# A change to a kernel

A Trainium2 kernel in raw Bass. Each change is traced through the code before it is run; then its result is given, and at the end why.

## The inputs

The reference program's inputs, by name, type and shape:

~~~text
L0_attn_x: float32 [16, 512, 128]
L0_attn_norm1_w: float32 [128]
L0_attn_in_proj_w: float32 [548, 128]
L0_attn_conv_w: float32 [288, 4]
L0_attn_conv_b: float32 [288]
L0_attn_A_log: float32 [4, 16]
L0_attn_dt_bias: float32 [4]
L0_attn_D: float32 [4]
L0_attn_out_proj_w: float32 [128, 256]
L0_attn_norm2_w: float32 [128]
L0_attn_gate_w: float32 [352, 128]
L0_attn_up_w: float32 [352, 128]
L0_attn_down_w: float32 [128, 352]
L0_ffn_weight_q: int8 [128, 128]
L0_ffn_weight_scale: float32 [128]
L0_ffn_bias: float32 [128]
~~~

## The kernel

This version passes the check below. Parts that the changes do not touch are left out, as marked.

~~~python
from contextlib import ExitStack
import numpy as np
import concourse.bass as bass
from concourse import mybir
ALU = mybir.AluOpType
ACT = mybir.ActivationFunctionType
AX = mybir.AxisListType
F32 = mybir.dt.float32
BF16 = mybir.dt.bfloat16
I8 = mybir.dt.int8
I32 = mybir.dt.int32
P = 128
NB, SEQ = 16, 512
BP = 2
PAIRS = NB // BP
T = BP * SEQ
NT = T // P
CB = SEQ // P
NH, DH, NS = 4, 64, 16
DI = NH * DH
NF = 352
FT = [128, 128, 96]
SUB = 32
NSUB = P // SUB
TAPS = 4
BCW = T // 4
# ... lines 27 to 30 left out
SEM_DMA = 16
C_CW, C_CB, C_BCW, C_BCB, C_D, C_DTB, C_ALOG, C_N1, C_N2 = 0, 8, 10, 14, 15, 17, 18, 19, 20
N_COLS = 21
R_ID, R_ONES, R_MASK, R_ALOG, R_WS, R_BIAS, R_SEL = 0, 1, 2, 3, 4, 5, 6
N_ROWS = 7
HL = P // BP
MID, OWN, NR = 4, 20, 24
def reused(engine, sem, n):
    if not (isinstance(n, int) and n == 0):
        engine.wait_ge(sem, n)
def build(nc, x, w_in, w_rep, w_gu, w_out, w_down, w_q, cols, rows, out):
    x_t = x.rearrange("b (c p) d -> (b c) p d", p=P)
    out_t = out.rearrange("b (c p) d -> (b c) p d", p=P)
    with ExitStack() as ctx:
# ... lines 45 to 52 left out
        wgu = sb("wgu", [P, 2, NF])
        wo = sb("wo", [P, 2, P])
        wd = sb("wd", [P, 3, P])
        wq8 = sb("wq8", [P, P // 4], I32)
        wq = sb("wq", [P, P], BF16)
        col = sb("col", [P, N_COLS])
        row = sb("row", [P, N_ROWS, P])
# ... lines 60 to 69 left out
        xa = sb("xa", [P, NT, P])
        xf = sb("xf", [P, NT, P])
# ... lines 72 to 82 left out
        xqT = sb("xqT", [P, 2, T], BF16)
# ... lines 84 to 115 left out
        hnT = sb("hnT", [P, T])
        sg = sb("sg", [P, T])
        ff = sb("ff", [P, 3, T])
        g = sb("g", [P, NT, P])
        res = sb("res", [P, NT, P])
        W0 = ps("W0", [P, T])
        W1 = ps("W1", [P, T])
        W2 = ps("W2", [P, T])
        X = ps("X", [P, SEQ])
        Xc = X[:, 0:DH * (CB - 1)].rearrange("p (d j) -> p d j", j=CB - 1)
        Y = ps("Y", [P, SEQ])
# ... lines 127 to 146 left out
        (keT_mm, keT_ready, g_mm, gs_ready, within_mm, ku_mm, state, o_mm, skip_added, yg_ready, out_mm, h_ready,
         h_sq, h_rstd, hn_ready, hnT_mm, hnT_ready, gu_mm, gsilu, ff_ready, down_mm,
         gq_mm, g_scaled, g_wscaled, g_bias, g_ready, s_ready, sg_done, part_ready, res_ready) = sems(
# ... lines 150 to 152 left out
        ident = row[:, R_ID, :]
        first_loads = [(col[:], cols), (row[:, 0:R_SEL], rows[:, 0:R_SEL]), (win[:], w_in), (wrep[:], w_rep), (wq8[:], w_q)]
        later_loads = [(row[:, R_SEL:], rows[:, R_SEL:]), (wgu[:], w_gu), (wo[:], w_out), (wd[:], w_down)]
        FIRST = SEM_DMA * len(first_loads)
        LATER = SEM_DMA * len(later_loads)
        POOL_SET_FIRST = 9
        def c(k, n=1):
# ... lines 160 to 165 stand in the diff
                stage(k, k % 2)
        def has_cur(k):
            return not isinstance(k, int) or k >= 0
        def has_next(k):
            return not isinstance(k, int) or k + 1 < PAIRS
        def has_norm(k):
            return not isinstance(k, int) or k + 2 < PAIRS
        def has_load(k):
            return not isinstance(k, int) or k + 3 < PAIRS
        def chunks(a):
            return a.rearrange("p (c t) -> p c t", t=P) if len(a.shape) == 2 else a.rearrange("p b (c t) -> p (b c) t", t=P)
        @block.sync
        def _(sp_):
            def tokens(t, q, first=0, n=NT):
                return t[bass.ds(q * NT + first, n)].rearrange("c p d -> p c d")
# ... lines 181 to 193 left out
            def stage(k, par):
                n = k + 1
                if has_cur(k):
                    reused(sp_, res_ready, 2 * k)
                    sp_.dma_start(xf[:], tokens(x_t, k)).then_inc(xf_in, SEM_DMA)
                if has_next(k):
                    sp_.wait_ge(rx_ready, n + 1)
                    lanes(rt, rx, lambda a, phase: a, rt_in)
                    sp_.wait_ge(k_parts, n + 1)
                    lanes(kc, kk, lambda a, phase: a[:, 1 - phase].rearrange("p (c t) -> p c t", t=P), kc_in)
                    sp_.wait_ge(q_parts, n + 1)
                    lanes(qf, qq, lambda a, phase: a[:, phase].rearrange("p (c t) -> p c t", t=P), qf_in)
                if has_load(k):
# ... lines 207 to 216 stand in the diff
            nc.gpsimd.memset(mhalf[:], -0.5).then_inc(pool_set, 1)
            nc.gpsimd.memset(eps[:, 0, :], 1e-5).then_inc(pool_set, 1)
            nc.gpsimd.memset(eps[:, 1, :], 1e-6).then_inc(pool_set, 1)
            nc.gpsimd.memset(hx[:, :, P:], float(np.sqrt(P * 1e-6))).then_inc(pool_set, 1)
# ... lines 221 to 225 left out
            def norm_factors(m):
                pool.wait_ge(mean_var, NT * (m + 1))
                TT(st[:, 0, :], mv[:, :, 1], eps[:, 0, :], ALU.add).then_inc(rstd_t, 1)
                pool.wait_ge(rstd_t, m + 1)
                TT(st[:, 1, :], st[:, 0, :], mhalf[:], ALU.pow).then_inc(rstd, 1)
                pool.wait_ge(rstd, m + 1)
                TT(st[:, 2, :], st[:, 1, :], st[:, 1, :], ALU.mult).then_inc(r1_t, 1)
                pool.wait_ge(r1_t, 3 * m + 1)
                TT(st[:, 3, :], st[:, 2, :], mv[:, :, 1], ALU.mult).then_inc(r1_t, 1)
                pool.wait_ge(r1_t, 3 * m + 2)
                TT(st[:, 3, :], st[:, 3, :], eps[:, 1, :], ALU.add).then_inc(r1_t, 1)
                pool.wait_ge(r1_t, 3 * m + 3)
                TT(st[:, 4, :], st[:, 3, :], mhalf[:], ALU.pow).then_inc(r1, 1)
            def factors_of_h(k, b):
# ... lines 240 to 245 stand in the diff
                n = k + 1
                if not has_cur(k):
                    norm_factors(k + 2)
                if has_next(k):
                    pool.wait_ge(big_ready, n + 1)
                    reused(pool, q_c, n)
# ... lines 252 to 254 left out
                    TT(ekq[:, 0].rearrange(sub, t=SUB), big[:, :, 0:P].rearrange(sub, t=SUB), own, ALU.subtract).then_inc(own_diff, 1)
                    TT(ekq[:, 1].rearrange(sub, t=SUB), own, big[:, :, 1:].rearrange(sub, t=SUB), ALU.subtract).then_inc(own_diff, 1)
# ... lines 257 to 259 left out
                    TT(mid_to_end, mids.unsqueeze(3).broadcast_to([P, CB, NSUB, NSUB]),
                       ends.unsqueeze(2).broadcast_to([P, CB, NSUB, NSUB]), ALU.subtract).then_inc(block_diff, 1)
                    TT(rx[:, :, 0:MID], big[:, :, 0:1].broadcast_to([P, CB, NSUB]), ends, ALU.subtract).then_inc(block_diff, 1)
                    pool.wait_ge(block_diff, 4 * n + 2)
                    TT(rx[:, :, OWN:], starts, mids, ALU.subtract).then_inc(block_diff, 1)
# ... lines 265 to 270 stand in the diff
                if has_next(k):
                    blocks = "p c (k t) -> p c k t"
                    pool.wait_ge(rt_in, LANES_IN * (n + 1))
                    pool.wait_ge(kc_in, LANES_IN * (n + 1))
                    reused(pool, keT_mm, 2 * n)
                    to_end = rt[:, :, MID + NSUB - 1:OWN:NSUB].unsqueeze(3).broadcast_to([P, NT, NSUB, SUB])
                    TT(ke[:].rearrange(blocks, t=SUB), kc[:].rearrange(blocks, t=SUB), to_end, ALU.mult).then_inc(ke_ready, 1)
# ... lines 278 to 280 left out
                    TT(q0b, qf[:].rearrange(blocks, t=SUB), rt[:, :, OWN:].unsqueeze(3).broadcast_to([P, NT, NSUB, SUB]), ALU.mult).then_inc(qa_ready, 1)
                    pool.wait_ge(qa_ready, n + 1)
                    reused(pool, g_mm, 2 * NH * n)
                    for i in range(NSUB - 1):
                        later = rt[:, :, MID + NSUB * i + i:MID + NSUB * i + NSUB - 1]
                        TT(qc[:, :, i, SUB * (i + 1):].rearrange(blocks, t=SUB), q0b[:, :, i + 1:, :],
                           later.unsqueeze(3).broadcast_to([P, NT, NSUB - 1 - i, SUB]), ALU.mult).then_inc(qc_ready, 1)
                    pool.wait_ge(qc_ready, 3 * (n + 1))
# ... lines 289 to 308 stand in the diff
                        TT(res[:, cc], g[:, cc], xf[:, cc], ALU.add).then_inc(res_ready, 1)
            stages(stage)
        @block.tensor
        def _(pe):
            mm, transpose = nc.tensor.matmul, nc.tensor.transpose
            def project_sequence(W, w, par, b):
                return mm(W[:, SEQ * b:SEQ * b + SEQ], w, xrT[:, par, b, TAPS - 1:], start=True, stop=True)
            def project(W, w, par, sem):
                for b in range(BP):
                    i_ = project_sequence(W, w, par, b)
                i_.then_inc(sem, 1)
            def spread_bc(W, sel, which):
                for j in range(4):
                    b, half = divmod(j, 2)
                    i_ = mm(W[HL * b:HL * b + HL, SEQ * half + BCW * which:SEQ * half + BCW * which + BCW],
                            sel[32 * j:32 * j + 32, :], bcn[32 * j:32 * j + 32, :], start=True, stop=True)
                i_.then_inc(rep_mm, 1)
            def front_tokens(m, W):
                pe.wait_ge(xr_ready, m + 1)
                for b in range(BP):
                    for j in range(CB * b, CB * b + CB):
                        i_ = transpose(W[:, P * j:P * j + P], xr[:, j, :], ident)
                    i_.then_inc(xrT_mm, 1)
            def front_bc(m, par):
                for j in range(4):
# ... lines 334 to 336 left out
                    i_ = mm(Y[32 * j:32 * j + 32, 0:BCW + TAPS - 1], win[:, 2 * DI:2 * DI + 2 * NS],
                            xrT[:, par, b, t0:t0 + BCW + TAPS - 1], start=True, stop=True)
                i_.then_inc(bc_mm, 1)
            def front_dt(m, par):
                for b in range(BP):
                    i_ = mm(X[HL * b:HL * b + HL, :], wrep[:], xrT[:, par, b, TAPS - 1:], start=True, stop=True)
                i_.then_inc(dt_mm, 1)
            def u_to_tokens(half, n, par, W):
                for j in range(CB):
                    for c_ in range(2):
                        t0 = (half * CB + j) * P
                        i_ = transpose(W[:, DI * j + P * c_:DI * j + P * c_ + P], u[:, par, c_, t0:t0 + P], ident)
                i_.then_inc(uT_mm, 1)
            def keys_to_tokens(k, b):
                for j in range(CB - 1):
                    i_ = transpose(Y[:, P * j:P * j + P], ke[:, CB * b + j, :], ident)
                i_.then_inc(keT_mm, 1)
            def scores(k, b, c_):
                W = (W1, W2)[c_]
                last = [None, None]
                for j in range(CB):
                    for i in range(NSUB):
                        s0 = SUB * i
                        for e in range(2):
                            r = slice(32 * (2 * c_ + e), 32 * (2 * c_ + e) + 32)
                            last[e] = mm(W[s0:s0 + SUB, SEQ * e + P * j + s0:SEQ * e + P * j + P],
                                         kc[r, CB * b + j, s0:s0 + SUB], qc[r, CB * b + j, i, s0:], start=True, stop=True)
                last[0].then_inc(g_mm, 1)
                last[1].then_inc(g_mm, 1)
            def state_terms(k, b):
                pe.wait_ge(keT_ready, 2 * k + b + 1)
                pe.wait_ge(uT_ready, 2 * k + 2)
                reused(pe, state, 2 * k + b)
                for j in range(CB - 1):
                    for hh in range(NH):
                        i_ = mm(Xc[32 * hh:32 * hh + 32, :, j],
                                keT[:, j, 32 * hh:32 * hh + 32], uT[:, CB * b + j, DH * hh:DH * hh + DH],
                                start=True, stop=True)
                i_.then_inc(ku_mm, 1)
            def outputs_within(k, b, c_):
                if b:
                    pe.wait_ge(skip_added, 4 * k + c_ + 1)
                pe.wait_ge(gs_ready, NH * (2 * k + b) + 2 * c_ + 2)
                for j in range(CB):
                    for e in range(2):
                        hh = 2 * c_ + e
                        i_ = mm(W0[DH * e:DH * e + DH, SEQ * c_ + P * j:SEQ * c_ + P * j + P],
                                uT[:, CB * b + j, DH * hh:DH * hh + DH], gs[:, hh, P * j:P * j + P], start=(j == 0),
                                stop=(j == 0), skip_group_check=True)
                i_.then_inc(within_mm, 1)
            def outputs_from_state(k, b):
                pe.wait_ge(q0_ready, k + 1)
                pe.wait_ge(state, 2 * k + b + 1)
                for j in range(1, CB):
                    for e in range(2):
                        for c_ in range(2):
                            r = slice(32 * (2 * c_ + e), 32 * (2 * c_ + e) + 32)
                            i_ = mm(W0[DH * e:DH * e + DH, SEQ * c_ + P * j:SEQ * c_ + P * j + P], sbd[r, :, j - 1],
                                    q0[r, CB * b + j, :], start=False, stop=True, skip_group_check=True)
                i_.then_inc(o_mm, 2)
            def output_projection(k, par, b):
                W = (Y, W0)[b]
                for j in range(CB):
                    for c_ in range(2):
# ... lines 401 to 411 stand in the diff
                w = FT[f]
                return mm(W[0:w, SEQ * b:SEQ * b + SEQ], wgu[:, which, P * f:P * f + w], hnT[:, SEQ * b:SEQ * b + SEQ],
                          start=True, stop=True)
            def gate_up(k, W, which, f):
                for b in range(BP):
                    if which == 0 and f == 0:
                        pe.wait_ge(hnT_ready, 2 * k + b + 1)
                    i_ = gate_up_sequence(k, W, which, f, b)
                i_.then_inc(gu_mm, 1)
            def normalised_to_features(k, W, b):
                pe.wait_ge(hn_ready, 2 * k + b + 1)
                for j in range(CB):
                    i_ = transpose(W[:, P * j:P * j + P], hn[:, CB * b + j, :], ident)
                i_.then_inc(hnT_mm, 1)
            def down(k, b):
                for j in range(CB * b, CB * b + CB):
                    for f in range(3):
                        w = FT[f]
# ... lines 430 to 458 stand in the diff
            pe.wait_ge(ones_set, 1)
            keep_busy(W0[:, 0:SEQ], 9)
            pe.wait_ge(scaled_first, 2)
            pe.wait_ge(act_set, 6)
            pe.wait_ge(pool_set, POOL_SET_FIRST)
            def z_last(n, par, b, W):
                mm(W, win[:, P:DI], xrT[:, par, b, TAPS - 1:], start=True, stop=True).then_inc(z_mm, 1)
# ... lines 466 to 469 left out
            def sum_squares(n):
                pe.wait_ge(bc_sq, n + 1)
                mm(Y[:, 0:BCW], row[:, R_ONES, :], bcs[:], start=True, stop=True).then_inc(ss_mm, 1)
            def quantised_to_features(n):
                pe.wait_ge(xq_ready, n + 1)
                pe.wait_ge(ss_ln, 4 * n + 1)
                for j in range(NT):
                    i_ = transpose(Yb[:, P * j:P * j + P], xq[:, j, :], identb[:])
                i_.then_inc(xqT_mm, 1)
# ... lines 479 to 482 left out
            def first_stage():
# ... lines 484 to 508 left out
                keys_to_tokens(0, 0)
                pe.wait_ge(uT_ready, 1)
                parts_in_place(0)
                scores(0, 0, 0)
            def stage(k, par):
                n, nxt = k + 1, 1 - par
                has_n = has_next(k)
# ... lines 516 to 530 stand in the diff
                reused(pe, s_ready, 2 * k)
                outputs_within(k, 0, 0)
# ... lines 533 to 545 stand in the diff
                outputs_within(k, 1, 1)
                pe.wait_ge(keT_ready, 2 * k + 2)
# ... lines 548 to 562 stand in the diff
                pe.wait_ge(yg_ready, 4 * k + 4)
                output_projection(k, par, 1)
                pe.wait_ge(q_c, n + 1)
                project(W2, win[:, 0:P], nxt, z_mm)
                pe.wait_ge(h_ready, 2 * k + 2)
                normalised_to_features(k, W0[:, 0:SEQ], 0)
                pe.wait_ge(state, 2 * k + 2)
# ... lines 570 to 577 left out
                pe.wait_ge(gsilu, 3 * k + 1)
# ... lines 579 to 581 left out
                pe.wait_ge(ff_ready, 3 * k + 1)
                gate_up(k, W2, 1, 1)
                pe.wait_ge(gsilu, 3 * k + 2)
                gate_up(k, W0, 0, 2)
                quantised_branch(k, par, 1)
                pe.wait_ge(ff_ready, 3 * k + 2)
                gate_up(k, W2, 1, 2)
# ... lines 589 to 594 stand in the diff
                pe.wait_ge(u_ready, 2 * n + 2)
# ... lines 596 to 601 stand in the diff
                    front_dt(k + 2, par)
                parts_in_place(n)
                pe.wait_ge(uT_ready, 2 * n + 2)
                pe.wait_ge(gsilu, 3 * k + 3)
                down(k, 0)
                scores(n, 0, 0)
                down(k, 1)
            stages(stage)
        @block.scalar
        def _(act):
            A = nc.scalar.activation
# ... lines 613 to 620 left out
            def evacuate_keys(k, b):
                act.wait_ge(keT_mm, 2 * k + b + 1)
                reused(act, ku_mm, 2 * k + b)
                A(keT[:], chunks(Y[:, 0:P * (CB - 1)]), ACT.Copy).then_inc(keT_ready, 1)
            def evacuate_u(n, half, W):
                act.wait_ge(uT_mm, 2 * n + half + 1)
                A(uT[:, CB * half:CB * half + CB, :], W[:].rearrange("p (c d) -> p c d", d=DI), ACT.Copy).then_inc(uT_ready, 1)
            def squares(k, b):
                act.wait_ge(h_ready, 2 * k + b + 1)
                for j in range(CB * b, CB * b + CB):
                    A(hnx[:, j, :], hx[:, j, :], ACT.Square, accum_out=hst[:, 0, j:j + 1]).then_inc(h_sq, 1)
            def evacuate_hnT(k, W, b):
                act.wait_ge(hnT_mm, 2 * k + b + 1)
                A(hnT[:, SEQ * b:SEQ * b + SEQ], W, ACT.Copy).then_inc(hnT_ready, 1)
# ... lines 635 to 643 stand in the diff
                A(ekq[:], ekq[:], ACT.Exp, scale=0.5).then_inc(own_exp, 1)
            def block_decays(n):
                act.wait_ge(block_diff, 4 * (n + 1))
                A(rx[:], rx[:], ACT.Exp, scale=0.5).then_inc(rx_ready, 1)
            def chunk_decays(n):
                act.wait_ge(rt_in, LANES_IN * (n + 1))
                reused(act, state, 2 * n)
                over = rt[:, :, NSUB - 1].rearrange("p (b j) -> p b j", j=CB)[:, :, 1:CB - 1]
                A(rho[:, :, :, 1:], over.unsqueeze(2).broadcast_to([P, BP, DH, CB - 2]), ACT.Copy).then_inc(rho_ready, 1)
# ... lines 653 to 701 left out
            def half_angles(n):
                act.preload_act_table_set("trig_and_small")
                act.wait_ge(atan_in, n + 1)
                A(sr[:], sr[:], ACT.Arctan).then_inc(atan, 1)
# ... lines 706 to 729 left out
            def first_stage():
# ... lines 731 to 754 left out
                for b in range(BP):
                    silu_z_last(0, b, W0[:, SEQ * b:SEQ * b + SEQ])
                evacuate_u(0, 0, W1)
# ... lines 758 to 768 stand in the diff
                    norms_of_bc(n)
                    evacuate_quantised(n, nxt)
                evacuate_keys(k, 1)
                if has_n:
                    own_decays(n)
                    block_decays(n)
                    half_angles(n)
# ... lines 776 to 801 stand in the diff
                evacuate_hnT(k, W0[:, 0:SEQ], 0)
                silu_z(n, W2)
                evacuate_hnT(k, W0[:, SEQ:T], 1)
                gate(0)
                silu_z_last(n, 0, X[:])
                silu_z_last(n, 1, Y[:])
# ... lines 808 to 814 left out
                scale_quantised(k, par, 1)
                place_own_queries(n)
                evacuate_keys(n, 0)
                silu_u(n, nxt, 1)
                if has_norm(k):
                    front_tokens(k + 2, par, W0)
                evacuate_u(n, 0, W1)
# ... lines 822 to 832 stand in the diff
            V = nc.vector
            def token_stats(m):
                dve.wait_ge(xa_in, SEM_DMA * (m + 1))
                reused(dve, mean_var, NT * m)
                for j in range(NT):
                    V.bn_stats(bst[:, j, :], xa[:, j, :]).then_inc(stats, 1)
                reused(dve, r1, m)
# ... lines 840 to 870 left out
            def convolve(n, par, c_, W, taps=range(TAPS - 1)):
                dve.wait_ge(u_tap, 2 * n + c_ + 1)
                for i in taps:
# ... lines 874 to 877 left out
                    V.scalar_tensor_tensor(uv, W[:].rearrange("p (b t) -> p b t", b=BP)[:, :, 0:SEQ - sh],
                                           c(C_CW + TAPS * c_ + i), uv, ALU.mult, ALU.add).then_inc(u_conv, 1)
            mask2 = row[:, R_MASK, :].unsqueeze(1).broadcast_to([P, 2 * CB, P])
            def mask_scores(k, b, c_):
                if b or not isinstance(k, int) or k > 0:
                    dve.wait_ge(within_mm, 4 * k + 2 * b - 1 + c_)
                dve.wait_ge(g_mm, NH * (2 * k + b) + 2 * c_ + 2)
                V.tensor_tensor(gs[:, 2 * c_:2 * c_ + 2, :].rearrange("p e (c t) -> p (e c) t", t=P),
                                chunks((W1, W2)[c_][:]), mask2, ALU.mult).then_inc(gs_ready, 2)
            def advance_state(k, b):
                dve.wait_ge(ku_mm, 2 * k + b + 1)
                dve.wait_ge(rho_ready, k + 1)
                reused(dve, o_mm, 2 * (2 * k + b))
# ... lines 891 to 899 stand in the diff
            def gate_outputs(k, par, b):
                tt = slice(SEQ * b, SEQ * b + SEQ)
                for c_ in range(2):
                    if b == 0:
                        dve.wait_ge(sz_ready, 3 * k + 2 * c_ + 1)
                    dve.wait_ge(skip_added, 2 * (2 * k + b) + c_ + 1)
                    V.tensor_tensor(u[:, par, c_, tt], u[:, par, c_, tt], sz[:, c_, tt], ALU.mult).then_inc(yg_ready, 1)
            def add_mixer(k, par, b):
                cc = slice(CB * b, CB * b + CB)
                dve.wait_ge(out_mm, 2 * k + b + 1)
                if b == 0:
                    reused(dve, sg_done, 2 * k)
                V.tensor_tensor(h[:, cc], chunks((Y[:], W0[:, 0:SEQ])[b]), xn[:, par, cc], ALU.add).then_inc(h_ready, 1)
            def add_down(k, b):
                cc = slice(CB * b, CB * b + CB)
# ... lines 915 to 921 left out
            def rms_normalise_h(k, b):
                dve.wait_ge(h_rstd, 2 * k + b + 1)
                cc = slice(CB * b, CB * b + CB)
                V.tensor_tensor(hn[:, cc], h[:, cc], hst[:, 1, cc].unsqueeze(2).broadcast_to([P, CB, P]),
                                ALU.mult).then_inc(hn_ready, 1)
# ... lines 927 to 940 left out
            def front(m):
                dve.wait_ge(bc_tap, m + 1)
                for i in range(TAPS - 1):
                    if i:
                        dve.wait_ge(bc_conv, 3 * m + i)
                    V.scalar_tensor_tensor(bc[:], Y[:, i:i + BCW], c(C_BCW + i), bc[:], ALU.mult, ALU.add).then_inc(bc_conv, 1)
                dve.wait_ge(dt_mm, m + 1)
                V.tensor_scalar(dt[:], X[:], c(C_DTB), 40.0, ALU.add, ALU.min).then_inc(sp_min, 1)
# ... lines 949 to 954 stand in the diff
                flat = "p c t -> p (c t)"
                def feed(f):
# ... lines 957 to 964 stand in the diff
                    for j in range(CB):
                        i_ = V.tensor_tensor_scan(big[:, j, 1:], ones[:, 0:P], lg[:, P * j:P * j + P], 0.0, ALU.mult, ALU.add)
                    i_.then_inc(big_ready, 1)
                def half_angles():
                    dve.wait_ge(sr_steps, 3 * n + 3)
                    V.scalar_tensor_tensor(sr[:], dt[:], omega[:], sr[:], ALU.mult, ALU.mult).then_inc(atan_in, 1)
                def normalise_bc():
                    dve.wait_ge(ss_ln, 4 * n + 4)
                    reused(dve, rep_mm, 2 * n)
                    V.tensor_tensor(bcn[:], bc[:], bcs[:], ALU.mult).then_inc(bcn_ready, 1)
# ... lines 975 to 1009 left out
                if not cur:
# ... lines 1011 to 1025 left out
                    V.scalar_tensor_tensor(rk[:], th[:], -1.0, th[:], ALU.mult, ALU.max).then_inc(fabs, 1)
# ... lines 1027 to 1031 left out
                    convolve(0, 0, 1, W2)
                    front(1)
                    token_scales(1, 1)
                    token_stats(2)
                    quantise(1, 1)
                    mask_scores(0, 0, 0)
# ... lines 1038 to 1076 stand in the diff
                angle_fractions()
                add_skip(k, par, 1)
                gate_outputs(k, par, 1)
                add_mixer(k, par, 0)
                key_base(W2)
                query_base(W2)
                add_mixer(k, par, 1)
# ... lines 1084 to 1159 left out
~~~

## The check

Each version is built for the chip and then run in the instruction-level simulator with its race detector on. The run must end, and the outputs must be finite and agree with the reference within bounds. A version can fail by a data race, a semaphore race, a deadlock, NaN or inf, wrong values, a read of memory that it has not written, or a refusal by the build. The simulator fills memory that was never written with NaN and refuses most reads of bytes that still belong to an earlier tile. The race detector takes semaphore waits and drains, with what follows from them, as order. Queue order serves between TensorE's matmuls and transposes, except in the row-tile case below; on another engine it does not order a compute instruction's write after an earlier compute instruction's read, whatever the distance. It also counts as data races, when nothing orders them, two engines on one PSUM bank and 32-partition quadrant, reads included; two matmuls from different row tiles of one tiling mode into one bank and quadrant; and two Pool instructions in which different Q7 cores both read or both write the same 16 partitions, the cores being counted from each operand's start partition. A wait on an engine's compute instruction covers its earlier compute instructions. Most reads of SBUF or PSUM bytes last written under another tensor's name are refused, padding included.

## Change 1, to the kernel above

~~~diff
--- before.py
+++ after.py
@@ -160,6 +160,10 @@
             return col[:, k:k + n]
         qc = qcb[:, :, 0:NSUB * P].rearrange("p c (i t) -> p c i t", t=P)
         q_own = qcb[:].rearrange("p c (i t) -> p c i t", t=P + SUB)[:, :, :, 0:SUB]
+        def g_of(k):
+            return xa if k == PAIRS - 1 else g
+        gate_place = (W1[:, 0:SEQ], W1[:, SEQ:T], W0[:, SEQ:T])
+        up_place = (W2[:, 0:SEQ], W2[:, SEQ:T], X[:])
         block = ctx.enter_context(nc.Block())
         def stages(stage):
             for k in range(-1, PAIRS):
@@ -207,10 +211,16 @@
                     load_x(k + 3)
                 if has_cur(k):
                     for b in range(BP):
+                        if not has_next(k) and b:
+                            for i in range(2):
+                                sp_.wait_ge(res_ready, 2 * k + 2 + i)
+                                c0 = CB + i * CB // 2
+                                sp_.dma_start(tokens(out_t, k, c0, CB // 2), res[:, c0:c0 + CB // 2]).then_inc(out_done, SEM_DMA)
+                            continue
                         sp_.wait_ge(res_ready, 2 * k + b + 1)
                         sp_.dma_start(tokens(out_t, k, CB * b, CB), res[:, CB * b:CB * b + CB]).then_inc(out_done, SEM_DMA)
             stages(stage)
-            sp_.wait_ge(out_done, SEM_DMA * BP * PAIRS)
+            sp_.wait_ge(out_done, SEM_DMA * (BP * PAIRS + 1))
         @block.gpsimd
         def _(pool):
             TT = nc.gpsimd.tensor_tensor
@@ -240,6 +250,27 @@
                 js = slice(CB * b, CB * b + CB)
                 pool.wait_ge(h_sq, NT * k + CB * b + CB)
                 TT(hst[:, 1, js], hst[:, 0, js], mhalf[:, js], ALU.pow).then_inc(h_rstd, 1)
+            def scale_and_bias(k):
+                gk = g_of(k)
+                pool.wait_ge(g_scaled, NT * (k + 1))
+                TT(gk[:], gk[:], row[:, R_WS, :].unsqueeze(1).broadcast_to([P, NT, P]), ALU.mult).then_inc(g_wscaled, 1)
+                pool.wait_ge(g_wscaled, k + 1)
+                TT(gk[:], gk[:], row[:, R_BIAS, :].unsqueeze(1).broadcast_to([P, NT, P]), ALU.add).then_inc(g_bias, 1)
+            def last_stage(k):
+                scale_and_bias(k)
+                for b in range(BP):
+                    cc = slice(CB * b, CB * b + CB)
+                    factors_of_h(k, b)
+                    pool.wait_ge(g_ready, k + 1)
+                    pool.wait_ge(xf_in, SEM_DMA * (k + 1))
+                    pool.wait_ge(out_done, SEM_DMA * BP * k)
+                    if b == 0:
+                        pool.wait_ge(yg_ready, 4 * k + 4)
+                    else:
+                        pool.wait_ge(hn_ready, 2 * k + 2)
+                    TT(res[:, cc], xa[:, cc], h[:, cc], ALU.mult).then_inc(sg_done, 1)
+                    pool.wait_ge(sg_done, 2 * k + b + 1)
+                    TT(res[:, cc], res[:, cc], xf[:, cc], ALU.add).then_inc(part_ready, 1)
             pool.wait_ge(pool_set, 3)
             norm_factors(0)
             def stage(k, par):
@@ -265,6 +296,9 @@
                     nc.gpsimd.tensor_scalar(rx[:, :, MID:OWN], rx[:, :, MID:OWN], 0.0, None, ALU.min).then_inc(block_diff, 1)
                     if has_cur(k) and has_norm(k):
                         norm_factors(k + 2)
+                if not has_next(k):
+                    last_stage(k)
+                    return
                 if has_cur(k):
                     for b in range(BP):
                         factors_of_h(k, b)
@@ -289,20 +323,12 @@
                     TT(q0b[:, :, 1:, :], q0b[:, :, 1:, :], rt[:, :, 0:NSUB - 1].unsqueeze(3).broadcast_to([P, NT, NSUB - 1, SUB]),
                        ALU.mult).then_inc(q0_ready, 1)
                 if has_cur(k):
-                    pool.wait_ge(g_scaled, NT * (k + 1))
-                    TT(g[:], g[:], row[:, R_WS, :].unsqueeze(1).broadcast_to([P, NT, P]), ALU.mult).then_inc(g_wscaled, 1)
-                    pool.wait_ge(g_wscaled, k + 1)
-                    TT(g[:], g[:], row[:, R_BIAS, :].unsqueeze(1).broadcast_to([P, NT, P]), ALU.add).then_inc(g_bias, 1)
+                    scale_and_bias(k)
                     pool.wait_ge(g_ready, k + 1)
                     pool.wait_ge(xf_in, SEM_DMA * (k + 1))
                     reused(pool, out_done, SEM_DMA * BP * k)
                     for b in range(BP):
                         cc = slice(CB * b, CB * b + CB)
-                        if not has_next(k):
-                            TT(res[:, cc], g[:, cc], h[:, cc], ALU.mult).then_inc(sg_done, 1)
-                            pool.wait_ge(sg_done, 2 * k + b + 1)
-                            TT(res[:, cc], res[:, cc], xf[:, cc], ALU.add).then_inc(part_ready, 1)
-                            continue
                         pool.wait_ge(s_ready, 2 * k + b + 1)
                         TT(g[:, cc], g[:, cc], h[:, cc], ALU.mult).then_inc(sg_done, 1)
                         pool.wait_ge(sg_done, 2 * k + b + 1)
@@ -401,11 +427,11 @@
                         i_ = mm(W[:, P * j:P * j + P], u[:, par, c_, SEQ * b + P * j:SEQ * b + P * j + P], wo[:, c_, :],
                                 start=(c_ == 0), stop=(c_ == 1))
                 i_.then_inc(out_mm, 1)
-            def quantised_branch(k, par, b):
-                if b:
+            def quantised_branch(k, par, b, W=Y):
+                if b and W is Y and has_next(k):
                     pe.wait_ge(g_scaled, NT * k + CB)
                 for j in range(CB):
-                    i_ = mm(Y[:, P * j:P * j + P], xqT[:, par, SEQ * b + P * j:SEQ * b + P * j + P], wq[:],
+                    i_ = mm(W[:, P * j:P * j + P], xqT[:, par, SEQ * b + P * j:SEQ * b + P * j + P], wq[:],
                             start=True, stop=True)
                 i_.then_inc(gq_mm, 1)
             def gate_up_sequence(k, W, which, f, b):
@@ -430,29 +456,62 @@
                         i_ = mm(W0[:, P * j:P * j + P], ff[0:w, f, P * j:P * j + P], wd[0:w, f, :],
                                 start=(f == 0), stop=(f == 2))
                 i_.then_inc(down_mm, 1)
-            def last_feed_forward(k, par):
+            def last_stage(k, par):
+                scores(k, 0, 1)
+                pe.wait_ge(g_scaled, NT * k + CB)
+                state_terms(k, 0)
+                pe.wait_ge(s_ready, 2 * k)
+                outputs_within(k, 0, 0)
+                outputs_within(k, 0, 1)
+                outputs_from_state(k, 0)
+                scores(k, 1, 0)
+                pe.wait_ge(keT_ready, 2 * k + 1)
+                pe.wait_ge(g_scaled, NT * (k + 1))
+                keys_to_tokens(k, 1)
+                scores(k, 1, 1)
+                state_terms(k, 1)
+                pe.wait_ge(yg_ready, 4 * k + 2)
+                output_projection(k, par, 0)
+                outputs_within(k, 1, 0)
+                outputs_within(k, 1, 1)
+                outputs_from_state(k, 1)
                 pe.wait_ge(state, 2 * k + 2)
-                quantised_branch(k, par, 1)
                 normalised_to_features(k, X[:], 0)
                 pe.wait_ge(hnT_ready, 2 * k + 1)
-                gate_up_sequence(k, W1, 1, 0, 0)
-                gate_up_sequence(k, W2, 0, 1, 0)
-                pe.wait_ge(h_ready, 2 * k + 2)
-                gate_up_sequence(k, W0, 0, 0, 0)
-                normalised_to_features(k, X[:], 1)
+                pe.wait_ge(gs_ready, NH * (2 * k + 2))
+                def half(W, which, f, b):
+                    i_ = mm(W[0:FT[f], :], wgu[:, which, P * f:P * f + FT[f]], hnT[:, SEQ * b:SEQ * b + SEQ], start=True, stop=True)
+                    i_.then_inc(gu_mm, 1)
+                def gate_half(f, b):
+                    if b:
+                        pe.wait_ge(gsilu, 3 * k + f + 1)
+                    half(gate_place[f], 0, f, b)
+                def up_half(f, b):
+                    if b:
+                        pe.wait_ge(ff_ready, 3 * k + f + 1)
+                    half(up_place[f], 1, f, b)
+                gate_half(0, 0)
+                up_half(0, 0)
+                pe.wait_ge(yg_ready, 4 * k + 4)
+                output_projection(k, par, 1)
+                gate_half(1, 0)
+                up_half(1, 0)
+                gate_half(2, 0)
+                up_half(2, 0)
+                normalised_to_features(k, Y[:], 1)
                 pe.wait_ge(hnT_ready, 2 * k + 2)
-                for W, which, f in ((W0, 0, 0), (W1, 1, 0), (W2, 0, 1)):
-                    gate_up_sequence(k, W, which, f, 1).then_inc(gu_mm, 1)
-                pe.wait_ge(gsilu, 3 * k + 1)
-                gate_up(k, W0, 1, 1)
-                pe.wait_ge(gsilu, 3 * k + 2)
-                gate_up(k, W2, 0, 2)
-                pe.wait_ge(ff_ready, 3 * k + 1)
-                for b in range(BP):
-                    gate_up_sequence(k, W1, 1, 2, b).then_inc(gu_mm, 1)
-                for b in range(BP):
-                    pe.wait_ge(ff_ready, 3 * k + 3 + b)
-                    down(k, b)
+                for f in range(3):
+                    gate_half(f, 1)
+                    up_half(f, 1)
+                down(k, 0)
+                pe.wait_ge(ff_ready, 3 * k + 6)
+                for i in range(2):
+                    for j in range(CB // 2 * i, CB // 2 * i + CB // 2):
+                        for f in range(3):
+                            w = FT[f]
+                            i_ = mm(Y[:, P * j:P * j + P], ff[0:w, f, SEQ + P * j:SEQ + P * j + P], wd[0:w, f, :],
+                                    start=(f == 0), stop=(f == 2))
+                    i_.then_inc(down_mm, 1)
             def keep_busy(W, n):
                 for _ in range(n):
                     mm(W, ones[:, 0:P], ones[:], start=True, stop=True)
@@ -516,15 +575,16 @@
                 if not has_cur(k):
                     first_stage()
                     return
-                if has_n:
-                    pe.wait_ge(xrT_ready, 2 * n + 2)
-                    if k == 0:
-                        pe.wait_ge(keT_ready, 1)
-                        pe.wait_ge(uT_ready, 2)
-                    sum_squares(n)
+                if not has_n:
+                    last_stage(k, par)
+                    return
+                pe.wait_ge(xrT_ready, 2 * n + 2)
+                if k == 0:
+                    pe.wait_ge(keT_ready, 1)
+                    pe.wait_ge(uT_ready, 2)
+                sum_squares(n)
                 scores(k, 0, 1)
-                if has_n:
-                    pe.wait_ge(dt_ready, n + 1)
+                pe.wait_ge(dt_ready, n + 1)
                 state_terms(k, 0)
                 if k == 0:
                     pe.wait_ge(sz_ready, 3)
@@ -533,13 +593,9 @@
                 scores(k, 1, 0)
                 outputs_within(k, 0, 1)
                 scores(k, 1, 1)
-                if has_n:
-                    quantised_to_features(n)
+                quantised_to_features(n)
                 outputs_from_state(k, 0)
-                if has_n:
-                    pe.wait_ge(xqT_ready, n + 1)
-                else:
-                    pe.wait_ge(keT_ready, 2 * k + 1)
+                pe.wait_ge(xqT_ready, n + 1)
                 keys_to_tokens(k, 1)
                 outputs_within(k, 1, 0)
                 state_terms(k, 1)
@@ -548,15 +604,6 @@
                 pe.wait_ge(yg_ready, 4 * k + 2)
                 output_projection(k, par, 0)
                 outputs_from_state(k, 1)
-                if not has_n:
-                    pe.wait_ge(h_ready, 2 * k + 1)
-                    quantised_branch(k, par, 0)
-                    pe.wait_ge(state, 2 * k + 2)
-                    keep_busy(X[:], 2)
-                    pe.wait_ge(yg_ready, 4 * k + 4)
-                    output_projection(k, par, 1)
-                    last_feed_forward(k, par)
-                    return
                 pe.wait_ge(gs_ready, NH * (2 * k + 2))
                 decays_to_compact(n, W2)
                 project(W1, win[:, DI:DI + P], nxt, u_mm)
@@ -589,6 +636,8 @@
                 pe.wait_ge(ke_ready, n + 1)
                 pe.wait_ge(g_scaled, NT * (k + 1))
                 keys_to_tokens(n, 0)
+                if not has_next(n):
+                    quantised_branch(n, nxt, 0, X)
                 if has_norm(k):
                     pe.wait_ge(gsilu, 3 * k + 3)
                     front_tokens(k + 2, W0)
@@ -596,6 +645,9 @@
                 u_to_tokens(0, n, nxt, W1)
                 pe.wait_ge(ff_ready, 3 * k + 3)
                 u_to_tokens(1, n, nxt, W2)
+                if not has_next(n):
+                    pe.wait_ge(keT_ready, 2 * n + 1)
+                    quantised_branch(n, nxt, 1)
                 if has_norm(k):
                     pe.wait_ge(keT_ready, 2 * n + 1)
                     front_bc(k + 2, par)
@@ -635,9 +687,10 @@
             def scale_quantised(k, par, b):
                 act.wait_ge(gq_mm, 2 * k + b + 1)
                 if b == 0:
-                    reused(act, res_ready, 2 * k)
+                    reused(act, res_ready, 2 * k if has_next(k) else 0)
+                W = X if b == 0 and not has_next(k) else Y
                 for j in range(CB):
-                    A(g[:, CB * b + j, :], Y[:, P * j:P * j + P], ACT.Copy,
+                    A(g_of(k)[:, CB * b + j, :], W[:, P * j:P * j + P], ACT.Copy,
                       scale=xscl[:, par, CB * b + j:CB * b + j + 1]).then_inc(g_scaled, 1)
             def own_decays(n):
                 act.wait_ge(own_diff, 2 * (n + 1))
@@ -758,11 +811,35 @@
                 evacuate_u(0, 1, W2)
                 evacuate_keys(0, 0)
                 softplus(1)
+            def silu_g(k):
+                act.wait_ge(g_bias, k + 1)
+                A(g_of(k)[:], g_of(k)[:], ACT.Silu).then_inc(g_ready, 1)
+            def last_stage(k):
+                def gate_half(f, b):
+                    w = FT[f]
+                    act.wait_ge(gu_mm, 6 * k + 6 * b + 2 * f + 1)
+                    if f or b:
+                        act.wait_ge(ff_ready, 3 * k + 3 * b + f - (0 if f else 2))
+                    A(sg[0:w, SEQ * b:SEQ * b + SEQ], gate_place[f][0:w, :], ACT.Silu).then_inc(gsilu, 1)
+                evacuate_keys(k, 1)
+                silu_g(k)
+                squares(k, 0)
+                evacuate_hnT(k, X[:], 0)
+                gate_half(0, 0)
+                squares(k, 1)
+                gate_half(1, 0)
+                gate_half(2, 0)
+                evacuate_hnT(k, Y[:], 1)
+                for f in range(3):
+                    gate_half(f, 1)
             def stage(k, par):
                 n, nxt = k + 1, 1 - par
                 has_n = has_next(k)
                 if not has_cur(k):
                     first_stage()
+                    return
+                if not has_n:
+                    last_stage(k)
                     return
                 if has_n:
                     root_of_steps(n)
@@ -776,26 +853,11 @@
                     sines(n, True)
                     chunk_decays(n)
                 squares(k, 0)
-                def silu_g():
-                    act.wait_ge(g_bias, k + 1)
-                    A(g[:], g[:], ACT.Silu).then_inc(g_ready, 1)
                 def gate(f):
                     w = FT[f]
                     act.wait_ge(gu_mm, 6 * k + (1, 3, 5)[f])
                     reused(act, ff_ready, 3 * k + f)
-                    A(sg[0:w, :], (W0 if has_n or f == 0 else W2)[0:w, :], ACT.Silu).then_inc(gsilu, 1)
-                if not has_n:
-                    scale_quantised(k, par, 0)
-                    evacuate_hnT(k, X[:], 0)
-                    squares(k, 1)
-                    scale_quantised(k, par, 1)
-                    act.preload_act_table_set("silu_and_others")
-                    evacuate_hnT(k, X[:], 1)
-                    gate(0)
-                    silu_g()
-                    gate(1)
-                    gate(2)
-                    return
+                    A(sg[0:w, :], W0[0:w, :], ACT.Silu).then_inc(gsilu, 1)
                 act.preload_act_table_set("silu_and_others")
                 squares(k, 1)
                 last_tap(n, 0, nxt)
@@ -822,11 +884,14 @@
                 evacuate_u(n, 1, W2)
                 if has_norm(k):
                     front_tap(k + 2)
-                    silu_g()
+                    silu_g(k)
                     silu_bc(k + 2)
                     softplus(k + 2)
                 else:
-                    silu_g()
+                    silu_g(k)
+                if not has_next(n):
+                    scale_quantised(n, nxt, 0)
+                    scale_quantised(n, nxt, 1)
             stages(stage)
         @block.vector
         def _(dve):
@@ -891,9 +956,9 @@
                 flat = "p d j -> p (d j)"
                 V.tensor_tensor_scan(sbd[:].rearrange(flat), rho[:, b].rearrange(flat), X[:, 0:DH * (CB - 1)], 0.0, ALU.mult,
                                      ALU.add).then_inc(state, 1)
-            def add_skip(k, par, b):
+            def add_skip(k, par, b, cs=range(2)):
                 tt = slice(SEQ * b, SEQ * b + SEQ)
-                for c_ in range(2):
+                for c_ in cs:
                     dve.wait_ge(o_mm, 2 * (2 * k + b) + c_ + 1)
                     V.scalar_tensor_tensor(u[:, par, c_, tt], u[:, par, c_, tt], c(C_D + c_), W0[:, SEQ * c_:SEQ * c_ + SEQ],
                                            ALU.mult, ALU.add).then_inc(skip_added, 1)
@@ -949,6 +1014,42 @@
             def steps(m):
                 dve.wait_ge(sp_ln, m + 1)
                 V.scalar_tensor_tensor(dt[:], X[:], c(C_DTB), dt[:], ALU.add, ALU.max).then_inc(dt_ready, 1)
+            def last_stage(k, par):
+                def feed_half(f, b):
+                    w, tt = FT[f], slice(SEQ * b, SEQ * b + SEQ)
+                    dve.wait_ge(gu_mm, 6 * k + 6 * b + 2 * f + 2)
+                    dve.wait_ge(gsilu, 3 * k + 3 * b + f + 1)
+                    V.tensor_tensor(ff[0:w, f, tt], sg[0:w, tt], up_place[f][0:w, :], ALU.mult).then_inc(ff_ready, 1)
+                def result(first, n, W, done):
+                    cc = slice(first, first + n)
+                    dve.wait_ge(down_mm, done)
+                    V.tensor_tensor(xa[:, cc], W, xa[:, cc], ALU.mult).then_inc(s_ready, 1)
+                    dve.wait_ge(s_ready, done)
+                    V.tensor_tensor(res[:, cc], res[:, cc], xa[:, cc], ALU.add).then_inc(res_ready, 1)
+                mask_scores(k, 0, 1)
+                advance_state(k, 0)
+                add_skip(k, par, 0)
+                gate_outputs(k, par, 0)
+                mask_scores(k, 1, 0)
+                mask_scores(k, 1, 1)
+                advance_state(k, 1)
+                add_mixer(k, par, 0)
+                add_skip(k, par, 1, range(1))
+                rms_normalise_h(k, 0)
+                add_skip(k, par, 1, range(1, 2))
+                gate_outputs(k, par, 1)
+                feed_half(0, 0)
+                add_mixer(k, par, 1)
+                feed_half(1, 0)
+                rms_normalise_h(k, 1)
+                feed_half(2, 0)
+                for f in range(3):
+                    feed_half(f, 1)
+                dve.wait_ge(part_ready, 1)
+                result(0, CB, chunks(W0[:, 0:SEQ]), 2 * k + 1)
+                dve.wait_ge(part_ready, 2)
+                for i in range(2):
+                    result(CB + i * CB // 2, CB // 2, chunks(Y[:, P * i * CB // 2:P * (i + 1) * CB // 2]), 2 * k + 2 + i)
             def stage(k, par):
                 n, nxt = k + 1, 1 - par
                 cur, has_n = has_cur(k), has_next(k)
@@ -957,8 +1058,7 @@
                     w = FT[f]
                     dve.wait_ge(gu_mm, 6 * k + (2, 4, 6)[f])
                     dve.wait_ge(gsilu, 3 * k + f + 1)
-                    W = W2 if has_n else (W1, W0)[f]
-                    V.tensor_tensor(ff[0:w, f, :], sg[0:w, :], W[0:w, :], ALU.mult).then_inc(ff_ready, 1)
+                    V.tensor_tensor(ff[0:w, f, :], sg[0:w, :], W2[0:w, :], ALU.mult).then_inc(ff_ready, 1)
                 def sum_decays():
                     dve.wait_ge(lg_ready, n + 1)
                     reused(dve, block_diff, 4 * n)
@@ -1038,39 +1138,18 @@
                     steps(1)
                     round_quantised(1)
                     return
+                if not has_n:
+                    last_stage(k, par)
+                    return
                 mask_scores(k, 0, 1)
                 advance_state(k, 0)
-                if has_n:
-                    sum_decays()
+                sum_decays()
                 mask_scores(k, 1, 0)
-                if has_n:
-                    half_angles()
+                half_angles()
                 mask_scores(k, 1, 1)
                 add_skip(k, par, 0)
                 gate_outputs(k, par, 0)
                 advance_state(k, 1)
-                if not has_n:
-                    add_mixer(k, par, 0)
-                    add_skip(k, par, 1)
-                    gate_outputs(k, par, 1)
-                    rms_normalise_h(k, 0)
-                    add_mixer(k, par, 1)
-                    rms_normalise_h(k, 1)
-                    feed(0)
-                    feed(1)
-                    dve.wait_ge(gsilu, 3 * k + 3)
-                    for b in range(BP):
-                        w, tt = FT[2], slice(SEQ * b, SEQ * b + SEQ)
-                        dve.wait_ge(gu_mm, 6 * k + 6 + b)
-                        V.tensor_tensor(ff[0:w, 2, tt], sg[0:w, tt], W1[0:w, tt], ALU.mult).then_inc(ff_ready, 1)
-                    for b in range(BP):
-                        cc = slice(CB * b, CB * b + CB)
-                        dve.wait_ge(down_mm, 2 * k + b + 1)
-                        dve.wait_ge(part_ready, b + 1)
-                        V.tensor_tensor(g[:, cc], chunks(W0[:])[:, cc], g[:, cc], ALU.mult).then_inc(s_ready, 1)
-                        dve.wait_ge(s_ready, 2 * k + b + 1)
-                        V.tensor_tensor(res[:, cc], res[:, cc], g[:, cc], ALU.add).then_inc(res_ready, 1)
-                    return
                 normalise_bc()
                 key_steps()
                 angles()
~~~

### Trace

1. Hunks in order.
 - Helpers `g_of`, `gate_place` (W1 bank 0, W1 bank 1, W0 bank 1) and `up_place` (W2 bank 0, W2 bank 1, X).
 - Sync: the last pair's second output is split into two DMAs, with the final `out_done` count one higher.
 - Pool: `scale_and_bias`, and `last_stage` writing `xa`, `res`, `sg_done`, `part_ready`.
 - Tensor: `quantised_branch` gets a W; a new `last_stage` uses W0, W1, W2, X, Y; stage 6 runs the last pair's quantised branch early into X and Y.
 - Scalar: `scale_quantised` reads X or Y and writes `xa` for k=7; a new `last_stage` with half gates on `sg`.
 - Vector: `add_skip` takes `cs`; a new `last_stage` with `feed_half` and `result`.

2. Output count. PAIRS = 16/2 = 8. Pairs 0..6 issue 14 DMAs and pair 7 issues 1 + 2, giving 17 = `BP * PAIRS + 1`. Pool's `pool.wait_ge(out_done, SEM_DMA * BP * k)` asks 224 at k=7, which is exactly all 14 earlier DMAs. The 15th DMA needs `res_ready` 15, which comes only after Pool's own `part_ready`, so no later DMA can fill the count.

3. `xa` as the last g. Could a load or a reader of x still be using it? `has_load(k)` is k+3 < 8, so the last load is issued at k=4. The readers sit partly in omitted lines; norms for pair 7 belong to stage 5 (`norm_factors(k + 2)`). ACT writes `xa` at the end of stage 6, after `gq_mm` 15, and PE reaches that after transposing `xr` for pair 7. Shape [P, NT, P] matches `g`. The omitted reader lines are not judged.

4. Stage 6, `quantised_branch(n, nxt, 0, X)`. Does X still hold z that ACT reads? PE has just waited `g_scaled, NT * (k + 1)`, incremented by ACT's `scale_quantised(k, par, 1)`, which follows `silu_z_last(n, 0, X[:])` in ACT's code; a wait covers earlier ACT instructions. `front_dt(k + 2, par)` is guarded by `has_norm(6)`, which is false. For Y, `pe.wait_ge(keT_ready, 2 * n + 1)` (15) follows ACT's evacuation of the keys. `gq_mm` becomes 15 and 16, which ACT awaits. X and Y are clear here.

5. Tensor `last_stage`, k=7, first part. `state_terms(k, 0)` overwrites X after `g_scaled` 60, the four b=0 scales. `keys_to_tokens(k, 1)` overwrites Y after `g_scaled` 64. `scores(k, 1, 0)` refills W1 after `outputs_within` waited `gs_ready`, so `mask_scores(k, 0, 0)` has read it; W2 likewise through c_=1. `output_projection(k, par, 0)` writes Y after `state_terms(k, 1)` waited `keT_ready` 16. `outputs_within(k, 1, c_)` waits `skip_added` 28 + c_ + 1, per bank of W0. The moved calls keep their waits.

6. Could it deadlock in the middle? DVE runs add_mixer(0), skip c0, rms(0), skip c1, gate(1), feed_half(0,0), add_mixer(1), feed_half(1,0), rms(1). rms(0) needs Pool's `h_rstd` 15, which needs ACT's `squares(k, 0)`, behind `silu_g(k)`; that needs `g_bias` 8 from Pool's first action. feed_half(0,0) needs `gsilu` 22 from ACT before `squares(k, 1)`. add_mixer(1) needs `out_mm` 16, which PE posts after `yg_ready` 32, earlier in DVE's list. Pool's b=0 part waits `yg_ready` 32, then `factors_of_h(k, 1)` feeds rms(1). No cycle appears.

7. Half counts. `gu_mm` starts at 42: gate/up pairs give 43..48 for b=0 and 49..54 for b=1. ACT waits 6k+6b+2f+1: 43, 45, 47, 49, 51, 53. DVE waits 44, 46, ..., 54. `gsilu` reaches 22..27 and `ff_ready` 22..27. ACT's reuse waits are 22 (f=1, b=0), 23 (f=2, b=0), 22 (f=0, b=1), 25, 26; each covers the previous reader of that `sg` half. These match.

8. Banks of the halves. W0 bank 1 for gate 2 comes after `yg_ready` 32, past skip c1. X for up 2 comes after `hnT_ready` 15. Second trips wait `gsilu` 3k+f+1 and `ff_ready` 3k+f+1. `normalised_to_features(k, Y[:], 1)` waits `hn_ready` 16, which covers DVE's add_mixer reads of Y and of W0 bank 0. `down(k, 0)` into W0 bank 0 is therefore clear, and its `ff` inputs were covered by `ff_ready` 24 in `up_half(2, 1)`.

9. The tail. After `pe.wait_ge(ff_ready, 3 * k + 6)`, PE runs `for i in range(2)` with `mm(Y[:, P * j:P * j + P], ...)`: i=0 writes j=0,1 (Y columns 0..255), and `i_.then_inc(down_mm, 1)` makes 16. Then i=1 immediately writes j=2,3 (columns 256..511) and makes 17. No wait stands between the two trips.
 DVE: `result(CB + i * CB // 2, CB // 2, chunks(Y[:, P * i * CB // 2:...]), 2 * k + 2 + i)` waits `down_mm` 16 at i=0, then `V.tensor_tensor(xa[:, cc], W, xa[:, cc], ALU.mult)` reads Y columns 0..255.
 Is Y more than one bank? `Y = ps("Y", [P, SEQ])`: 512 fp32 columns are 2 KiB, one bank; W0..W2 at two banks each plus X and Y fill eight. The halves are thus the same bank and all four quadrants.

10. Does any other edge order them? The DVE read depends on `part_ready` 2 and `down_mm` 16, neither of which covers the six i=1 matmuls, issued after the increment to 16. PE waits on nothing after `ff_ready` 27, which DVE posts before the read. So PE's write for i=1 and DVE's read for i=0 are unordered. The Trainium skill's PSUM page states that a TensorE write and a VectorE read in one bank and quadrant collide even at disjoint columns.

11. The remaining access, `result(0, CB, chunks(W0[:, 0:SEQ]), 15)`, reads W0 bank 0 while PE writes Y, a different bank. Its `res` add follows `part_ready` 1. The Sync DMAs wait `res_ready` 15, 16 and 17. These close.

12. Forecast: counts and progress hold; the certain fault is the Y bank shared by PE's second half of the last down projection and DVE's read of the first half. The race detector counts unordered access on any schedule, so a data race is expected first.

Verdict before the run: it fails with a data race (chance of passing: 4 in 100).

### Result

The version failed with a data race.

~~~text
PsumBankConflict: PSUM bank conflict (core 0): DVE READ(Y) and the earlier PE WRITE(Y) both use PSUM bank 7, partitions 0-31, and nothing orders them: the earlier instruction is PE instruction #2705 and engine DVE is only synchronized with PE instructions through #2699.
Prior Instruction I-3859 :  PE Matmult out=[dt.float32@Y_set+384:[[512, 128], [1, 128]]] in=[dt.float32@wd_set+256:[[384, 96], [1, 128]], dt.float32@ff_set+2944:[[3072, 96], [1, 128]]] start_tensor_calc=False stop_tensor_calc=True tile_size=(128, 128) tile_position=(0, 0)  update:S[down_mm]++1
Current Instruction I-6151 : DVE TensorTensor wait:S[down_mm]>=16 out=[dt.float32@xa_set+512:[[1024, 128], [1, 256]]] in=[dt.float32@Y_set:[[512, 128], [1, 256]], dt.float32@xa_set+512:[[1024, 128], [1, 256]]] op=AluOpType.mult  update:S[s_ready]++1
~~~

## Trying a fix

Steps 9 and 10 found this. DVE instruction I-6151 waits `down_mm` 16, covering PE through #2699; #2705, six matmuls later, writes `Y_set+384` in bank 7. The second half needs its own bank: X is already free at `ff_ready` 27.

~~~diff
--- before.py
+++ after.py
@@ -510,5 +510,5 @@
                         for f in range(3):
                             w = FT[f]
-                            i_ = mm(Y[:, P * j:P * j + P], ff[0:w, f, SEQ + P * j:SEQ + P * j + P], wd[0:w, f, :],
+                            i_ = mm((Y, X)[i][:, P * j:P * j + P], ff[0:w, f, SEQ + P * j:SEQ + P * j + P], wd[0:w, f, :],
                                     start=(f == 0), stop=(f == 2))
                     i_.then_inc(down_mm, 1)
@@ -1050,5 +1050,5 @@
                 dve.wait_ge(part_ready, 2)
                 for i in range(2):
-                    result(CB + i * CB // 2, CB // 2, chunks(Y[:, P * i * CB // 2:P * (i + 1) * CB // 2]), 2 * k + 2 + i)
+                    result(CB + i * CB // 2, CB // 2, chunks((Y, X)[i][:, P * i * CB // 2:P * (i + 1) * CB // 2]), 2 * k + 2 + i)
             def stage(k, par):
                 n, nxt = k + 1, 1 - par
~~~

PE now writes X while DVE reads Y, so the banks differ. X last held the up half of f=2, read by `feed_half(2, 1)`, which posts `ff_ready` 27 before either trip starts. Both sides keep columns 256 to 511 for i=1, and no count or space changes. The remaining risk is a second fault in the new last stage, or in left-out lines, that this first report hid. Chance of passing: 85 in 100.

The patched version passed the check.

The run confirms that, with trip 1 in X, no race is reported and the results stay within bounds; it settles nothing about a chip, on which the patched version was not run. The patch cures the fault. It adds no wait, so DVE may still evacuate the first half while PE computes the second, and it gives up no part of the change. The two hunks were tested only together.

## Why change 1 failed

The deciding rule is the Trainium skill's PSUM page: guard PSUM by bank and quadrant, not by address. In the kernel before the change, `down(k, b)` put each sequence in its own bank of W0. A chip would be harmed where the two overlap in time: measured collisions of a TensorE write with a VectorE read raise `PSUM_COLLISION` even at disjoint columns and mostly spoil the read. This kernel on a chip: not run.

The trace in hindsight. Steps 9 and 10 decided it, and they hold. The recounts agree: `out_done` 224 and 17 DMAs, `gu_mm` 43 to 54, `ff_ready` up to 27, `down_mm` 15, 16, 17. The pass of the patched version supports steps 2 to 8 on progress and on the other banks within the simulator; it settles nothing about the chip. Step 3 rested partly on left-out readers of `xa`, as it said.

To carry over. When a matmul group is split so that evacuation can begin after its first part, check that the parts lie in different PSUM banks or different quadrants, or that the next part waits for the reader: disjoint columns of one bank and quadrant can still collide when nothing orders the two accesses.
